# A change to a kernel

A Trainium2 kernel in raw Bass. Each change is traced through the code before it is run; then its result is given, and at the end why.

## The inputs

From the reference program:

~~~python
kernel_name = 'mk_conv_preact_d4_conv_nchw512_r2_dc5b54'
~~~

The reference program's inputs, by name, type and shape:

~~~text
x: float32 [32, 256, 28, 28]
L0_conv_gate_w: float32 [8, 256]
L0_conv_gate_b: float32 [8]
L0_conv_expert_w: float32 [8, 256, 256]
L1_conv_dw_w: float32 [256, 1, 3, 3]
L1_conv_dw_b: float32 [256]
L1_conv_bn1_g: float32 [256]
L1_conv_bn1_b: float32 [256]
L1_conv_bn1_m: float32 [256]
L1_conv_bn1_v: float32 [256]
L1_conv_pw_w: float32 [256, 256, 1, 1]
L1_conv_pw_b: float32 [256]
L1_conv_bn2_g: float32 [256]
L1_conv_bn2_b: float32 [256]
L1_conv_bn2_m: float32 [256]
L1_conv_bn2_v: float32 [256]
L2_conv_Wqkv: float32 [256, 768]
L2_conv_bqkv: float32 [768]
L2_conv_Wln: float32 [256, 256]
L2_conv_bln: float32 [256]
~~~

## The kernel

This version passes the check below. Parts that the changes do not touch are left out, as marked.

~~~python
from contextlib import ExitStack
import concourse.bass as bass
from concourse import mybir
ALU = mybir.AluOpType
ACT = mybir.ActivationFunctionType
F32 = mybir.dt.float32
F32R = mybir.dt.float32r
BF16 = mybir.dt.bfloat16
AX = mybir.AxisListType
P = 128
IMAGES = 32
C = 256
J = C // P
H = W = 28
HW = H * W
HALF = HW // 2
EXPERTS = 8
# ... lines 18 to 20 left out
TOK = 112
M = HW // TOK
BOX_ROWS = 3
STRIPS = 4
SUB = P // STRIPS
PACKED = EXPERTS // STRIPS
GATE_STEPS = 15
XW = HW + 2
UNROLL = 2
STAGES = 7
# ... lines 31 to 38 left out
QUARTER = HW // STRIPS
GN_SQ, GN_VAR, GN_R, GN_DONE = 1, 2, 3, 4
class Image:
# ... lines 42 to 47 left out
    def times(self, per, more=0):
        if self.pair is None:
            return per * self.offset + more
        return self.pair * (per * UNROLL) + (per * self.offset + more)
    @property
    def odd(self):
# ... lines 54 to 61 left out
    def first(self):
# ... lines 63 to 66 left out
class Count:
    def __init__(self, sem, per=1):
        self.sem, self.per = sem, per
    def at(self, image, count=None):
        return image.times(self.per, self.per if count is None else count)
class DmaCount:
    def __init__(self, sems):
        self.sems = sems
    def of(self, image):
        return self.sems[image.odd]
    def at(self, image):
        turn = 16 * (image.offset // 2 + 1)
        return turn if image.pair is None else image.pair * 16 + turn
def build(nc, x, gate_wT, gate_b, expert_rows, mix_pattern, dw_w, channel_params, pw_wT, w_qk, b_qk, w_vT, w_ln, group_mean, ident, out):
    with ExitStack() as ctx:
        def sb(name, shape, dt=F32):
            return ctx.enter_context(nc.sbuf_tensor(name, shape, dt))
        def sem(name):
            return ctx.enter_context(nc.semaphore(name))
        def sig(name, per=1):
            return Count(sem(name), per)
# ... lines 88 to 104 left out
        bn_scale = sb("bn_scale", [P, 2, J])
        bn_shift = sb("bn_shift", [P, 2, J])
        bn_tmp = sb("bn_tmp", [P, 2, J])
        qk_mean = sb("qk_mean", [P, J, 2])
        bqk_mean = sb("bqk_mean", [1, 2])
# ... lines 110 to 117 stand in the diff
        h = sb("h", [P, 2, J, HW])
        x2 = sb("x2", [P, 2, J, HW])
        xn2 = sb("xn2", [P, J, HW])
        xn2_parts = sb("xn2_parts", [P, 2, J, HW], F32R)
        q2 = sb("q2", [P, J, HW])
# ... lines 123 to 125 left out
        q4 = fourth[:, 0:J * HW].rearrange("p (j n) -> p j n", j=J)
        junk = sb("junk", [P, M * C], BF16)
# ... lines 128 to 130 left out
        hq_parts = sb("hq_parts", [P, 2, J, HW], F32R)
        h_parts, q_parts = hq_parts, hq_parts
        x3 = sb("x3", [P, J, HW])
# ... lines 134 to 137 left out
        wv_ln = x2[:, 1].rearrange("p j n -> p (j n)")[:, 0:2 * J * C].rearrange("p (w j n) -> p w j n", w=2, j=J)
# ... lines 139 to 142 left out
        gn_in = sb("gn_in", [P, 4, 4])
        gn_avg = sb("gn_avg", [P, 4, 4])
# ... lines 145 to 148 left out
        gn_r, gn_s = gn_rs[:, 0], gn_rs[:, 1]
# ... lines 150 to 153 left out
        zz = sb("zz", [P, 2, EXPERTS, EXPERTS])
        excess = sb("excess", [P, EXPERTS])
        support = sb("support", [P, 2, EXPERTS])
        tau = sb("tau", [P, 4])
# ... lines 158 to 164 stand in the diff
        ymask = sb("ymask", [P, J])
        k_sum = sb("k_sum", [TOK, M])
        k_eps = sb("k_eps", [TOK, M])
        k_rec = sb("k_rec", [TOK, M])
# ... lines 169 to 174 left out
        conv_ps = ctx.enter_context(nc.psum_tensor("conv_ps", [P, 4, 512], F32))
        tile_ps = ctx.enter_context(nc.psum_tensor("tile_ps", [P, 3, 512], F32))
        small_ps = ctx.enter_context(nc.psum_tensor("small_ps", [P, 512], F32))
        held = {name: sem(f"held_{name}") for name in ("dve", "pool", "sp")}
        def hold(eng, name):
            eng.sem_inc(held[name], 1)
# ... lines 181 to 185 left out
        setup_pe = sem("setup_pe")
        setup_pool = sem("setup_pool")
        bias_moved = sem("bias_moved")
        x_loaded = DmaCount([sem("x_loaded_even"), sem("x_loaded_odd")])
# ... lines 190 to 196 stand in the diff
        mean_column = sig("mean_column")
# ... lines 198 to 204 stand in the diff
        dw_step = [sig(f"dw_step{j}", TAPS) for j in range(J)]
        h_ready = sig("h_ready", J)
        h_over_sum = sig("h_over_sum", J)
        hmask_step = sig("hmask_step")
# ... lines 209 to 212 left out
        y_over_sum = sig("y_over_sum", J)
# ... lines 214 to 253 left out
        x_dram = x.rearrange("b (j p) h w -> b p j (h w)", p=P)
        out_dram = out.rearrange("b (j p) h w -> b p j (h w)", p=P)
        def half(j):
            return slice(j * P, (j + 1) * P)
        def split(tile):
            return tile.rearrange("p (a n) -> p a n", a=2)
# ... lines 260 to 264 left out
        def x3_of(E):
            return x1[:, E.odd] if E.pair is None and E.offset == IMAGES - 1 else x3[:]
        def image_rows(tile):
            return tile.rearrange("p (h w) -> p h w", w=W)
        def conv_banks(j):
            return conv_ps[:, 2 * j:2 * j + 2, 0:HALF]
        def run(eng, step):
            first, last = 8, IMAGES - 2
            for t in range(-1, first):
                step(Image(None, t))
            with eng.Fori(first // UNROLL, last // UNROLL) as pair:
# ... lines 276 to 282 left out
        gate_loads = [
            (gmean[:], group_mean),
            (gate_w_sb[:], gate_wT.rearrange("(j p) k -> p j k", p=P)),
            (gate_b_sb[:], gate_b[None, :].to_broadcast([P, EXPERTS])),
# ... lines 287 to 294 left out
            (dw_sb[:], dw_w.rearrange("(j p) a b c -> p j (a b c)", p=P)),
            (idn[:], ident),
            (pw_raw, pw_wT.rearrange("(j p) o -> p j o", p=P)),
        ]
# ... lines 299 to 305 stand in the diff
                sp.dma_start(dst, src).then_inc(w_loaded, 16)
            for g in range(PACKED):
                for s in range(STRIPS):
                    sp.dma_start(expert_sb[:, g, s, :], expert_rows[:, g, s, :]).then_inc(experts_loaded, 16)
            def step(t):
                Z, E, F = t + 1, t - 4, t - 5
                if Z.active and (Z.pair is not None or Z.offset > 0):
# ... lines 313 to 319 stand in the diff
                    sp.dma_start(out_dram[E.times(1)], x3[:]).then_inc(stored.of(E), 16)
                if F.in_tail:
                    for j in range(J):
                        sp.wait_ge(tail_step.sem, tail_step.at(F - (IMAGES - TAIL), 5 * (j + 1)))
                        sp.dma_start(out_dram[F.offset][:, j, :], x3_of(F)[:, j, :]).then_inc(tail_stored, 16)
            run(sp, step)
            sp.wait_ge(tail_stored, 16 * J * TAIL)
            for last in (Image(None, IMAGES - TAIL - 2), Image(None, IMAGES - TAIL - 1)):
                sp.wait_ge(stored.of(last), stored.at(last))
                for rows in rows_added:
                    sp.wait_ge(rows.of(last), rows.at(last))
        @block.tensor
        def _(pe):
            def setup():
                pe.wait_ge(w_loaded, LOADED)
                for i in range(J):
                    for d in range(J):
                        mm = nc.tensor.matmul(tile_ps[:, 0, i * C:(i + 1) * C], wvT_sb[:, d, half(i)],
                                              wln_sb[:, d, :], start=(d == 0), stop=(d == J - 1))
                mm.then_inc(setup_pe, 1)
                for o in range(J):
                    for d in range(J):
                        mm = nc.tensor.matmul(tile_ps[:, 1, o:o + 1], wln_sb[:, d, half(o)], bv_col[:, d:d + 1],
# ... lines 343 to 346 left out
                for d in range(J):
                    mm = nc.tensor.matmul(tile_ps[:, 2, 0:C], bv_col[:, d:d + 1].to_broadcast([P, P]), wln_sb[:, d, :],
                                          start=(d == 0), stop=(d == J - 1))
                mm.then_inc(setup_pe, 1)
# ... lines 351 to 360 left out
            def group_means(Z, A, C_, E):
                if A.active:
                    pe.wait_ge(gate_step.sem, gate_step.at(A, 4))
                elif A.started:
# ... lines 365 to 370 stand in the diff
                        pe.wait_ge(gn_sums[layer].sem, gn_sums[layer].at(img))
                nc.tensor.matmul(small_ps[:, 0:16], gmean[:], gn_in[:].rearrange("p l n -> p (l n)"), start=True,
                                 stop=True).then_inc(gn_mm.sem, 1)
            def gate_logits(A):
                pe.wait_ge(gn_read.sem, gn_read.at(A))
                pe.wait_ge(gate_step.sem, gate_step.at(A, 3))
                for j in range(J):
                    mm = nc.tensor.matmul(small_ps[:, 0:EXPERTS], ones[:], gate_in[:, j, :], start=(j == 0),
                                          stop=(j == J - 1))
                mm.then_inc(gate_mm.sem, 1)
            def conv_tile(j, parts, first=True, last=True):
                for i, (wt, act) in enumerate(parts):
                    for a in range(2):
                        mm = nc.tensor.matmul(conv_ps[:, 2 * j + a, 0:HALF], wt[:, half(j)],
                                              act[:, a * HALF:(a + 1) * HALF],
                                              start=(first and i == 0), stop=(last and i == len(parts) - 1),
                                              skip_group_check=True)
                return mm
            def by_parts(wt, act):
                return [(wt[:, u, i, :], act[:, v, i, :]) for i in range(J) for u, v in ((0, 0), (0, 1), (1, 0))]
            def to_tokens(b, bank, source):
                for s, m in enumerate(PAIRS[b]):
                    for i in range(J):
                        mm = nc.tensor.transpose(tile_ps[0:TOK, bank, s * C + i * P:s * C + (i + 1) * P],
                                                 source[:, i, m * TOK:(m + 1) * TOK], idn[:])
                return mm
            def key_sums(D):
# ... lines 398 to 401 left out
                for n in range(2 * M):
                    m, strip = n % M, n % STRIPS
                    weight, keys, cols = (k_rec[:, m:m + 1], k2, slice(0, C)) if n < M else (k_rec2[:, m:m + 1], k4, slice(C, 2 * C))
                    mm = nc.tensor.matmul(tile_ps[strip * SUB:(strip + 1) * SUB, KSUM_BANK, cols],
                                          weight.to_broadcast([TOK, SUB]), keys[:, m, :], start=(m < STRIPS),
                                          stop=(m + STRIPS >= M), skip_group_check=True)
                mm.then_inc(ksum_mm.sem, 1)
            def key_norms(E):
                pe.wait_ge(ksum_read.sem, ksum_read.at(E))
                for c in range(J):
                    mm = nc.tensor.matmul(tile_ps[:, KSUM_BANK, c:c + 1], k_rows[:, 1, half(c)], ones[:, 0:1], start=True,
                                          stop=True, skip_group_check=True)
                mm.then_inc(knorm_mm.sem, 1)
            def attention_weights(E):
                pe.wait_ge(kx_lo.sem, kx_lo.at(E))
                pe.wait_ge(ksum_read.sem, ksum_read.at(E))
                for c in range(J):
                    dst = tile_ps[:, ATTN_BANK, c * C:(c + 1) * C]
                    nc.tensor.matmul(dst, k_rows[:, 0, half(c)], bv_ln[:], start=True, stop=False)
                    for i in range(J):
                        for u, v in ((0, 0), (0, 1), (1, 0)):
                            mm = nc.tensor.matmul(dst, kx_parts[:, u, i, half(c)], w_out[:, v, i, :], start=False,
                                                  stop=(i == J - 1 and u == 1))
                mm.then_inc(attn_w_mm.sem, 1)
            def value_out(B, D, E, F, j):
                wait_free((B, x1_ready, j + 1), (D, y_ready, j + 1), (E, q2_ready, j + 1))
                conv_tile(j, by_parts(w_out, xn2_parts), last=False).then_inc(value_mm.sem, 1)
            def attention_out(E, j):
                pe.wait_ge(attn_lo.sem, attn_lo.at(E))
                pe.wait_ge(q_lo.sem, q_lo.at(E))
                conv_tile(j, by_parts(attn_parts, q_parts), first=False).then_inc(attn_mm.sem, 1)
# ... lines 433 to 437 left out
            def keys(D):
                pe.wait_ge(xn2_lo.sem, xn2_lo.at(D))
                before = [[(D - 1, attn_lo, J)], [(D - 1, kx_lo, 1)], [(D - 1, knorm_read, 1)], [(D, k2_ready, 2)]]
                for b in range(4):
                    wait_free(*before[b])
                    for s, m in enumerate(PAIRS[b]):
                        dst = tile_ps[0:TOK, K_BANK[b], s * C:(s + 1) * C]
                        nc.tensor.matmul(dst, ones16[:], bqk16[:, C:2 * C], start=True, stop=False)
                        for i in range(J):
                            for u, v in ((0, 0), (0, 1), (1, 0)):
                                mm = nc.tensor.matmul(dst, xn2_parts[:, u, i, m * TOK:(m + 1) * TOK],
                                                      wqk[:, v, i, C:2 * C], start=False, stop=(i == J - 1 and u == 1))
                    mm.then_inc(k_mm.sem, 1)
# ... lines 451 to 454 left out
            def query_sums(D):
                pe.wait_ge(q4_ready.sem, q4_ready.at(D))
                pe.wait_ge(xT_ready.sem, xT_ready.at(D, 4))
                for j in range(J):
                    for s in range(STRIPS):
                        mm = nc.tensor.matmul(tile_ps[s * SUB:(s + 1) * SUB, Q4_BANK, 0:QUARTER], ones[:, 0:SUB],
                                              q4[:, j, s * QUARTER:(s + 1) * QUARTER], start=(j == 0), stop=(j == J - 1),
                                              skip_group_check=True)
                mm.then_inc(q4_sum.sem, 1)
            def query_scales(D):
                pe.wait_ge(alpha_step.sem, alpha_step.at(D))
                pe.wait_ge(xT_ready.sem, xT_ready.at(D, 6))
                for a in range(2):
                    for s in range(2):
                        row = (2 * a + s) * SUB
                        mm = nc.tensor.matmul(tile_ps[:, ALPHA_BANK[a], s * QUARTER:(s + 1) * QUARTER],
                                              idn[:, row:row + 1].to_broadcast([P, P]), q_alpha[:, 1, :], start=True,
                                              stop=True)
                    mm.then_inc(alpha_mm.sem, 1)
# ... lines 474 to 479 left out
            def mix_experts(A):
                pe.wait_ge(experts_loaded, EXPERTS_LOADED)
                pe.wait_ge(gate_step.sem, gate_step.at(A))
                for g in range(PACKED):
                    for s in range(STRIPS):
                        mm = nc.tensor.matmul(small_ps[s * SUB:(s + 1) * SUB, :], mix_w[:, g, :], expert_sb[:, g, s, :],
# ... lines 486 to 502 stand in the diff
                pe.wait_ge(xT_ready.sem, xT_ready.at(D))
                for i in range(J):
                    for m in range(M):
                        mm = nc.tensor.matmul(tile_ps[:, KX_BANK, i * C:(i + 1) * C], xT[:, m, half(i)], k2[:, m, :],
                                              start=(m == 0), stop=(m == M - 1))
                mm.then_inc(kx_mm.sem, 1)
            def step(t):
                Z, A, B, C_, D, E, F = (t + 1 - n for n in range(STAGES))
                if E.active:
                    value_out(B, D, E, F, 0)
                    key_norms(E)
                    attention_weights(E)
                    value_out(B, D, E, F, 1)
                if A.active:
                    gate_logits(A)
                if t.first:
# ... lines 519 to 535 left out
                if t.first:
# ... lines 537 to 541 left out
                if t.pair is not None or t.offset < IMAGES + STAGES - 3:
                    group_means(Z, A, C_, E)
            run(pe, step)
        @block.vector
        def _(dve):
# ... lines 547 to 551 left out
            def parts_of(dst, source):
                did(nc.vector.tensor_copy(dst[:, 0], source))
                did(nc.vector.tensor_tensor(dst[:, 1], source, dst[:, 0].bitcast(F32), ALU.subtract))
            dve.wait_ge(gate_loaded, GATE_LOADED)
            def setup_weights():
                dve.wait_ge(w_loaded, LOADED)
                for j in range(J):
                    for s in range(2):
                        cols = slice(s * C, (s + 1) * C)
                        did(nc.vector.tensor_reduce(qk_mean[:, j, s:s + 1], wqk_raw[:, j, cols], AX.X, ALU.add))
                        did(nc.vector.tensor_scalar(qk_mean[:, j, s:s + 1], qk_mean[:, j, s:s + 1], 1.0 / C, None, ALU.mult))
                        did(nc.vector.tensor_scalar(wqk_raw[:, j, cols], wqk_raw[:, j, cols], qk_mean[:, j, s:s + 1], None,
                                                    ALU.subtract))
                for s in range(2):
                    cols = slice(s * C, (s + 1) * C)
                    did(nc.vector.tensor_reduce(bqk_mean[:, s:s + 1], bqk_row[:, cols], AX.X, ALU.add))
                    did(nc.vector.tensor_scalar(bqk_mean[:, s:s + 1], bqk_mean[:, s:s + 1], 1.0 / C, None, ALU.mult))
                    did(nc.vector.tensor_scalar(bqk_row[:, cols], bqk_row[:, cols], bqk_mean[:, s:s + 1], None,
                                                ALU.subtract))
                did(nc.vector.tensor_copy(bqk_parts[:, 0, :], bqk_row))
                did(nc.vector.tensor_tensor(bqk_rest[:, 0, :], bqk_row, bqk_parts[:, 0, :], ALU.subtract))
# ... lines 573 to 592 left out
            def variances(A):
# ... lines 594 to 598 left out
                nc.vector.tensor_tensor(gn_sq[:], mean, mean, ALU.mult).then_inc(gn.sem, 1)
                dve.wait_ge(gn.sem, gn.at(A, GN_SQ))
                nc.vector.scalar_tensor_tensor(gn_var[:], mean_sq, GN_EPS, gn_sq[:], ALU.add,
                                               ALU.subtract).then_inc(gn.sem, 1)
            def scales_shifts(A):
                dve.wait_ge(gn_sqrt.sem, gn_sqrt.at(A))
                nc.vector.reciprocal(gn_r, gn_sd[:]).then_inc(gn.sem, 1)
                dve.wait_ge(gn.sem, gn.at(A, GN_R))
                nc.vector.scalar_tensor_tensor(gn_s, gn_avg[:, :, 0:2], -1.0, gn_r, ALU.mult,
                                               ALU.mult).then_inc(gn.sem, 1)
            def box_scale(A, F):
# ... lines 610 to 612 left out
                nc.vector.tensor_scalar(box_rs[:], gn_rs[:, :, 3, :], 1.0 / TAPS, None, ALU.mult).then_inc(box_scaled.sem, 1)
            def gate_logits(A):
                s = gate_step
                dve.wait_ge(gn.sem, gn.at(A))
                nc.vector.scalar_tensor_tensor(pooled[:, 0, :], gn_in[:, 0, 0:2], 1.0 / HW, gn_r[:, 0, :], ALU.mult,
                                               ALU.mult).then_inc(s.sem, 1)
                dve.wait_ge(s.sem, s.at(A, 1))
                nc.vector.tensor_tensor(pooled[:, 1, :], pooled[:, 0, :], gn_s[:, 0, :], ALU.add).then_inc(s.sem, 1)
                dve.wait_ge(s.sem, s.at(A, 2))
                nc.vector.tensor_tensor(gate_in[:], gate_w_sb[:],
                                        pooled[:, 1, :].unsqueeze(2).to_broadcast([P, J, EXPERTS]),
                                        ALU.mult).then_inc(s.sem, 1)
            def sparsemax(A):
                s = gate_step
                dve.wait_ge(gate_mm.sem, gate_mm.at(A))
                nc.vector.tensor_tensor(z[:], small_ps[:, 0:EXPERTS], gate_b_sb[:], ALU.add).then_inc(s.sem, 1)
                dve.wait_ge(s.sem, s.at(A, 4))
                nc.vector.tensor_tensor(zz[:, 0], z[:].unsqueeze(1).to_broadcast([P, EXPERTS, EXPERTS]),
                                        z[:].unsqueeze(2).to_broadcast([P, EXPERTS, EXPERTS]),
                                        ALU.subtract).then_inc(s.sem, 1)
# ... lines 633 to 635 left out
                nc.vector.tensor_reduce(excess[:], zz[:, 1], AX.X, ALU.add).then_inc(s.sem, 1)
                dve.wait_ge(s.sem, s.at(A, 7))
                nc.vector.tensor_scalar(support[:, 0, :], excess[:], 1.0, None, ALU.is_lt).then_inc(s.sem, 1)
                nc.vector.scalar_tensor_tensor(support[:, 1, :], excess[:], 1.0, z[:], ALU.is_lt,
                                               ALU.mult).then_inc(s.sem, 1)
                dve.wait_ge(s.sem, s.at(A, 9))
                nc.vector.tensor_reduce(tau[:, 0:2], support[:], AX.X, ALU.add).then_inc(s.sem, 1)
# ... lines 643 to 645 left out
                nc.vector.scalar_tensor_tensor(tau[:, 3:4], tau[:, 1:2], 1.0, tau[:, 2:3], ALU.subtract,
                                               ALU.mult).then_inc(s.sem, 1)
                dve.wait_ge(s.sem, s.at(A, 12))
                nc.vector.scalar_tensor_tensor(gate[:], z[:], tau[:, 3:4], mix_const[:, 0:EXPERTS], ALU.subtract,
                                               ALU.mult).then_inc(s.sem, 1)
                dve.wait_ge(s.sem, s.at(A, 13))
                nc.vector.tensor_reduce(gate_own[:], gate[:].rearrange("p (g k) -> p g k", g=PACKED), AX.X,
                                        ALU.add).then_inc(s.sem, 1)
# ... lines 654 to 657 left out
                nc.vector.scalar_tensor_tensor(mix_w[:], gate_own[:].unsqueeze(2).to_broadcast([P, PACKED, SUB]), zeros[:],
                                               mix_const[:, EXPERTS:].unsqueeze(1).to_broadcast([P, PACKED, SUB]),
                                               ALU.max, ALU.mult).then_inc(s.sem, 1)
            def depthwise(B, turns):
                for j, tap in TAP_TURNS[turns]:
                    if tap == 0:
                        dve.wait_ge(xpad_ready.sem, xpad_ready.at(B, j + 1))
                        if (B - 2).active:
                            dve.wait_ge(h_lo.sem, h_lo.at(B - 2))
                    acc = h[:, B.odd, j, :].rearrange("p (h w) -> p h w", w=W)
                    view = xpad[:, j, tap // 3:tap // 3 + H, tap % 3:tap % 3 + W]
                    scalar = dw_sb[:, j, tap:tap + 1]
                    if tap == 0:
                        dve.wait_ge(w_loaded, LOADED)
                        ins = nc.vector.tensor_scalar(acc, view, scalar, None, ALU.mult)
                    else:
                        dve.wait_ge(dw_step[j].sem, dw_step[j].at(B, tap))
                        ins = nc.vector.scalar_tensor_tensor(acc, view, scalar, acc, ALU.mult, ALU.add)
                    ins.then_inc(dw_step[j].sem, 1)
            def h_mask(C_):
                dve.wait_ge(h_over_sum.sem, h_over_sum.at(C_))
# ... lines 679 to 681 left out
            def h_low(C_):
                for j in range(J):
                    dve.wait_ge(h_hi.sem, h_hi.at(C_, j + 1))
                    nc.vector.scalar_tensor_tensor(h_parts[:, 1, j, :], h[:, C_.odd, j, :], hmask[:, j:j + 1],
                                                   h_parts[:, 0, j, :].bitcast(F32), ALU.mult,
                                                   ALU.subtract).then_inc(h_lo.sem, 1)
            def make_x2(C_):
                dve.wait_ge(y_ready.sem, y_ready.at(C_))
                dve.wait_ge(y_over_sum.sem, y_over_sum.at(C_))
                nc.vector.tensor_scalar(ymask[:], y_over[:], 0.0, None, ALU.is_gt).then_inc(ymask_step.sem, 1)
                dve.wait_ge(ymask_step.sem, ymask_step.at(C_))
                for j in range(J):
# ... lines 694 to 699 stand in the diff
                for j in range(J):
# ... lines 701 to 707 stand in the diff
                    dve.wait_ge(stored.of(E - 1), stored.at(E - 1))
                for j in range(J):
                    if (E - 1).active:
                        dve.wait_ge(x3pad_ready.sem, x3pad_ready.at(E - 1, j + 1))
                    dve.wait_ge(attn_mm.sem, attn_mm.at(E, j + 1))
                    nc.vector.scalar_tensor_tensor(split(x3_of(E)[:, j, :]), conv_banks(j), b_out[:, j:j + 1],
                                                   split(x2[:, E.odd, j, :]), ALU.add, ALU.add,
                                                   accum_out=gn_in[:, 3, j:j + 1]).then_inc(x3_ready.sem, 1)
            def box_in_tail(F):
                s, turn = tail_step, F - (IMAGES - TAIL)
                for rows in rows_added:
                    last = Image(None, IMAGES - TAIL - 1)
                    dve.wait_ge(rows.of(last), rows.at(last))
                for j in range(J):
# ... lines 722 to 724 left out
                    nc.vector.tensor_tensor(rows[:, 1:1 + H, :], pad[:, 1:1 + H, 0:W], inner, ALU.add).then_inc(s.sem, 1)
                    dve.wait_ge(s.sem, s.at(turn, done + 1))
                    nc.vector.tensor_tensor(rows[:, 1:1 + H, :], rows[:, 1:1 + H, :], pad[:, 1:1 + H, 2:2 + W],
                                            ALU.add).then_inc(s.sem, 1)
                    dve.wait_ge(s.sem, s.at(turn, done + 2))
                    nc.vector.tensor_tensor(inner, rows[:, 0:H, :], rows[:, 1:1 + H, :], ALU.add).then_inc(s.sem, 1)
                    dve.wait_ge(s.sem, s.at(turn, done + 3))
                    nc.vector.tensor_tensor(inner, inner, rows[:, 2:2 + H, :], ALU.add).then_inc(s.sem, 1)
                    dve.wait_ge(s.sem, s.at(turn, done + 4))
                    nc.vector.tensor_tensor(image_rows(out), image_rows(out), inner, ALU.add).then_inc(s.sem, 1)
            def box_row_sums(F):
                dve.wait_ge(x3pad_ready.sem, x3pad_ready.at(F))
                dve.wait_ge(setup_pool, SETUP_POOL)
                if (F - 1).active:
                    for rows in rows_added:
                        dve.wait_ge(rows.of(F - 1), rows.at(F - 1))
                nc.vector.tensor_tensor(*row_operands(0), ALU.add).then_inc(row_step.sem, 1)
                dve.wait_ge(row_step.sem, row_step.at(F, 1))
                nc.vector.tensor_tensor(*row_operands(1), ALU.add).then_inc(row_step.sem, 1)
            def q_low(E):
                for j in range(J):
                    dve.wait_ge(q_hi.sem, q_hi.at(E, j + 1))
                    nc.vector.tensor_tensor(q_parts[:, 1, j, :], q2[:, j, :], q_parts[:, 0, j, :].bitcast(F32),
                                            ALU.subtract).then_inc(q_lo.sem, 1)
# ... lines 749 to 753 left out
            def attention_weights_low(E):
                dve.wait_ge(attn_hi.sem, attn_hi.at(E))
                for c in range(J):
                    nc.vector.scalar_tensor_tensor(attn_parts[:, 1, c, :], tile_ps[:, ATTN_BANK, c * C:(c + 1) * C],
                                                   k_inv[:, 1, c:c + 1], attn_parts[:, 0, c, :].bitcast(F32),
                                                   ALU.mult, ALU.subtract).then_inc(attn_lo.sem, 1)
            def x2_low(D):
                for j in range(J):
                    dve.wait_ge(xn2_hi.sem, xn2_hi.at(D, j + 1))
                    nc.vector.tensor_tensor(xn2_parts[:, 1, j, :], xn2[:, j, :], xn2_parts[:, 0, j, :].bitcast(F32),
                                            ALU.subtract).then_inc(xn2_lo.sem, 1)
            def reciprocal_sums(D):
                dve.wait_ge(k2_ready.sem, k2_ready.at(D))
                nc.vector.tensor_scalar(k_eps[:], k_sum[:], DIV_EPS, None, ALU.add).then_inc(rec_step.sem, 1)
# ... lines 768 to 772 left out
                nc.vector.tensor_tensor(k_rec2[:], k_rec[:], k_rec[:], ALU.mult).then_inc(rec_step.sem, 1)
            def q_scales(D):
                dve.wait_ge(q_root.sem, q_root.at(D))
                nc.vector.tensor_scalar(q_alpha[:, 0, :], q_norm[:], NORM_EPS * DIV_EPS, float(HW) ** 0.5, ALU.max,
                                        ALU.mult).then_inc(alpha_step.sem, 1)
# ... lines 778 to 781 left out
            def scale_q(D):
                for a in range(2):
                    dve.wait_ge(alpha_mm.sem, alpha_mm.at(D, a + 1))
                    tokens = q2[:, :, a * HALF:(a + 1) * HALF]
                    nc.vector.tensor_tensor(tokens, tokens, tile_ps[:, ALPHA_BANK[a], 0:HALF].unsqueeze(1).to_broadcast([P, J, HALF]),
                                            ALU.mult).then_inc(qa_ready.sem, 1)
            def kx_low(E):
                dve.wait_ge(kx_hi.sem, kx_hi.at(E))
                nc.vector.tensor_tensor(kx_parts[:, 1], tile_ps[:, KX_BANK, :].rearrange("p (i c) -> p i c", i=J),
                                        kx_parts[:, 0].bitcast(F32), ALU.subtract).then_inc(kx_lo.sem, 1)
            def step(t):
                Z, A, B, C_, D, E, F = (t + 1 - n for n in range(STAGES))
# ... lines 794 to 802 left out
                    q_low(E)
                if B.active:
                    depthwise(B, slice(0, 1))
                if E.active:
# ... lines 807 to 812 stand in the diff
                    x2_low(D)
                if E.active:
                    make_x3(E)
                if B.active:
                    depthwise(B, slice(1, 3))
                if C_.active:
                    h_mask(C_)
                if F.in_tail:
                    box_in_tail(F)
                elif F.active:
# ... lines 823 to 828 stand in the diff
                    depthwise(B, slice(3, 12))
                if D.active:
                    q_scales(D)
                if C_.active:
                    make_x2(C_)
                if B.active and not D.active:
                    depthwise(B, slice(12, None))
# ... lines 836 to 839 left out
                if B.active and D.active:
                    depthwise(B, slice(12, None))
# ... lines 842 to 845 left out
        def _(act):
# ... lines 847 to 860 left out
            def sum_squares(layer, img, source, ready):
                for j in range(J):
                    act.wait_ge(ready.sem, ready.at(img, j + 1))
                    nc.scalar.activation(junk[:, j * HW:(j + 1) * HW], source[:, j, :], ACT.Square,
                                         accum_out=gn_in[:, layer, 2 + j:3 + j]).then_inc(gn_sums[layer].sem, 1)
            def normalise(A, layer, outs, source, signal):
                act.wait_ge(gn.sem, gn.at(A))
                for j in range(J):
                    nc.scalar.activation(outs[j], source[j], ACT.Identity, bias=gn_s[:, layer, j:j + 1],
                                         scale=gn_r[:, layer, j:j + 1]).then_inc(signal.sem, 1)
            def normalise_x2(A, D):
# ... lines 872 to 874 left out
                normalise(A, 2, [xn2[:, j, :] for j in range(J)], [x2[:, D.odd, j, :] for j in range(J)], xn2_ready)
            def normalise_x3(F):
# ... lines 877 to 880 left out
                act.wait_ge(box_scaled.sem, box_scaled.at(F))
                for j in range(J):
                    nc.scalar.activation(x3pad[:, j, 1:1 + H, 1:1 + W], image_rows(x3_of(F)[:, j, :]),
                                         ACT.Identity, bias=box_rs[:, 1, j:j + 1],
# ... lines 885 to 910 stand in the diff
                elif (D - 1).active:
                    act.wait_ge(attn_mm.sem, attn_mm.at(D - 1))
                act.wait_ge(qa_ready.sem, qa_ready.at(D))
                for j in range(J):
                    nc.scalar.copy(q_parts[:, 0, j, :], q2[:, j, :]).then_inc(q_hi.sem, 1)
            def copy_tokens(D, tiles):
# ... lines 917 to 919 left out
                for m in tiles:
                    act.wait_ge(xT_mm.sem, xT_mm.at(D, m // 2 + 1))
                    nc.scalar.activation(xT[:, m, :], tile_ps[0:TOK, XT_BANK[m // 2], m % 2 * C:(m % 2 + 1) * C],
                                         ACT.Identity, scale=k_rec[:, m:m + 1]).then_inc(xT_ready.sem, 1)
            def key_rows(E):
# ... lines 925 to 927 left out
                nc.scalar.copy(k_rows[:], tile_ps[:, KSUM_BANK, :].rearrange("p (a c) -> p a c", a=2)).then_inc(ksum_read.sem, 1)
            def key_norms(E):
                act.wait_ge(knorm_mm.sem, knorm_mm.at(E))
                nc.scalar.activation(k_norm[:], tile_ps[:, KSUM_BANK, 0:J], ACT.Sqrt, scale=1.0 / SUB).then_inc(knorm_read.sem, 1)
            def fourth_powers(D):
                act.wait_ge(k2_ready.sem, k2_ready.at(D))
                act.wait_ge(q4_sum.sem, q4_sum.at(D))
                nc.scalar.activation(k4[:], k2[:], ACT.Square).then_inc(k4_ready.sem, 1)
            def attention_weights_high(E):
                act.wait_ge(attn_w_mm.sem, attn_w_mm.at(E))
                act.wait_ge(kinv_step.sem, kinv_step.at(E))
                for c in range(J):
                    nc.scalar.activation(attn_parts[:, 0, c, :], tile_ps[:, ATTN_BANK, c * C:(c + 1) * C],
                                         ACT.Identity, scale=k_inv[:, 1, c:c + 1]).then_inc(attn_hi.sem, 1)
            def x2_high(D):
# ... lines 943 to 945 left out
                for j in range(J):
                    nc.scalar.copy(xn2_parts[:, 0, j, :], xn2[:, j, :]).then_inc(xn2_hi.sem, 1)
            def relu_h(B, j):
                act.wait_ge(dw_step[j].sem, dw_step[j].at(B))
                nc.scalar.activation(h[:, B.odd, j, :], h[:, B.odd, j, :], ACT.Relu, bias=bn_shift[:, 0, j:j + 1],
                                     scale=bn_scale[:, 0, j:j + 1]).then_inc(h_ready.sem, 1)
# ... lines 952 to 960 stand in the diff
                if (C_ - 2).active:
                    act.wait_ge(attn_mm.sem, attn_mm.at(C_ - 2))
                for j in range(J):
                    nc.scalar.activation(h_parts[:, 0, j, :], h[:, C_.odd, j, :], ACT.Identity,
                                         scale=hmask[:, j:j + 1]).then_inc(h_hi.sem, 1)
# ... lines 966 to 974 stand in the diff
                    act.wait_ge(x3_ready.sem, x3_ready.at(C_ - 2))
                act.wait_ge(pw_mm.sem, pw_mm.at(C_, j + 1))
                nc.scalar.activation(split(x2[:, C_.odd, j, :]), conv_banks(j), ACT.Relu,
                                     bias=bn_shift[:, 1, j:j + 1],
                                     scale=bn_scale[:, 1, j:j + 1]).then_inc(y_ready.sem, 1)
            def square_k(D, m):
# ... lines 981 to 984 left out
                nc.scalar.activation(k2[:, m, :], tile_ps[0:TOK, K_BANK[m // 2], m % 2 * C:(m % 2 + 1) * C], ACT.Square,
                                     accum_out=k_sum[:, m:m + 1]).then_inc(k2_ready.sem, 1)
            def square_q(D):
                if (D - 1).active:
                    act.wait_ge(q_lo.sem, q_lo.at(D - 1))
                for j in range(J):
                    act.wait_ge(q_mm.sem, q_mm.at(D, j + 1))
                    nc.scalar.activation(split(q2[:, j, :]), conv_banks(j), ACT.Square,
                                         bias=bq_col[:, j:j + 1]).then_inc(q2_ready.sem, 1)
            def fourth_powers_q(D):
                if (D - 1).active:
                    act.wait_ge(ksum_mm.sem, ksum_mm.at(D - 1))
                for j in range(J):
                    act.wait_ge(q2_ready.sem, q2_ready.at(D, j + 1))
                    nc.scalar.activation(q4[:, j, :], q2[:, j, :], ACT.Square).then_inc(q4_ready.sem, 1)
# ... lines 1000 to 1004 left out
            def kx_high(E):
# ... lines 1006 to 1008 left out
                nc.scalar.copy(kx_parts[:, 0], tile_ps[:, KX_BANK, :].rearrange("p (i c) -> p i c", i=J)
                               ).then_inc(kx_hi.sem, 1)
            def step(t):
                Z, A, B, C_, D, E, F = (t + 1 - n for n in range(STAGES))
# ... lines 1013 to 1035 left out
                if C_.active:
                    sum_over_h(C_, 1)
                    h_high(C_)
                if t.first:
                    setup()
# ... lines 1041 to 1048 stand in the diff
                    fourth_powers_q(D)
                if C_.active:
                    relu_y(C_, 0)
                    sum_over_y(C_, 0)
                    relu_y(C_, 1)
# ... lines 1054 to 1057 left out
                if E.active:
                    junk_free((Z, gn_sums[0]))
                    sum_squares(3, E, x3_of(E), x3_ready)
                if D.active:
                    fourth_powers(D)
                if C_.active:
                    junk_free((E, gn_sums[3]), (Z, gn_sums[0]))
# ... lines 1065 to 1070 stand in the diff
                if D.active:
                    q_high(C_, D)
                    kx_high(D)
            run(act, step)
        @block.gpsimd
        def _(pool):
# ... lines 1077 to 1083 left out
            nc.gpsimd.memset(gn_in[:], 0.0).then_inc(setup_pool, 1)
            nc.gpsimd.memset(below[:, 0:1], -DW_BELOW).then_inc(setup_pool, 1)
            nc.gpsimd.memset(below[:, 1:2], -PW_BELOW).then_inc(setup_pool, 1)
            def normalise_x1(A, B, C_):
# ... lines 1088 to 1090 left out
                    for count in dw_step:
                        pool.wait_ge(count.sem, count.at(C_))
                hold(pool, "pool")
                for j in range(J):
                    nc.gpsimd.tensor_scalar(xpad[:, j, 1:1 + H, 1:1 + W],
# ... lines 1096 to 1101 stand in the diff
                for n in range(BOX_ROWS):
                    if n:
                        pool.wait_ge(rows_added[n - 1].of(F), rows_added[n - 1].at(F))
                    hold(pool, "pool")
                    rows = row_sums[:, :, n:n + H, :].rearrange("p j h w -> p j (h w)")
                    pool.dma_start(out_dram[F.times(1)], rows, accum_op=ALU.add).then_inc(rows_added[n].of(F), 16)
            def step(t):
                Z, A, B, C_, D, E, F = (t + 1 - n for n in range(STAGES))
                if B.active:
# ... lines 1111 to 1116 stand in the diff
SETUP_DVE = SETUP_BN + 10 + 2 + 2 + 2 + 3
SETUP_CENTRED = 12 + 6
SETUP_POOL = 10
K_BANK, XT_BANK, KX_BANK = [0, 1, 2, 0], [1, 2, 0, 1], 1
Q4_BANK, ALPHA_BANK, KSUM_BANK, ATTN_BANK = 2, [0, 2], 2, 0
def kernel(x, L0_conv_gate_w, L0_conv_gate_b, L0_conv_expert_w, L1_conv_dw_w, L1_conv_dw_b, L1_conv_bn1_g,
# ... lines 1123 to 1128 left out
    group_mean = ((c[:, None] // GROUP) == (c[None, :] // GROUP)).astype(np.float32) / (GROUP * HW)
# ... lines 1130 to 1160 left out
~~~

## The check

Each version is built for the chip and then run in the instruction-level simulator with its race detector on. The run must end, and the outputs must be finite and agree with the reference within bounds. A version can fail by a data race, a semaphore race, a deadlock, NaN or inf, wrong values, a read of memory that it has not written, or a refusal by the build. The simulator fills memory that was never written with NaN and refuses most reads of bytes that still belong to an earlier tile.

## Change 1, to the kernel above

~~~diff
--- before.py
+++ after.py
@@ -110,8 +110,9 @@
         bq_col = sb("bq_col", [P, J])
         b_out = sb("b_out", [P, J])
         bv_ln = sb("bv_ln", [P, C])
-        x0 = sb("x0", [P, 2, J, XW])
-        mixed = sb("mixed", [P, J * C])
+        x0 = sb("x0", [P, 2, J, HW])
+        x0_parts = sb("x0_parts", [P, 2, J, XW], F32R)
+        mixed_parts = sb("mixed_parts", [P, 2, J * C], F32R)
         mix_w = sb("mix_w", [P, PACKED, SUB])
         x1 = sb("x1", [P, 2, J, HW])
         xpad = sb("xpad", [P, J, PH, PW])
@@ -158,7 +159,7 @@
         gate = sb("gate", [P, EXPERTS])
         gate_own = sb("gate_own", [P, PACKED])
         below = sb("below", [P, 2])
-        over = sb("over", [P, 2, J, HW], BF16)
+        over = sb("over", [P, 2, HW], BF16)
         h_over = sb("h_over", [P, J])
         hmask = sb("hmask", [P, J])
         y_over = sb("y_over", [P, J])
@@ -190,7 +191,7 @@
         stored = DmaCount([sem("stored_even"), sem("stored_odd")])
         rows_added = [DmaCount([sem(f"rows{n}_added_even"), sem(f"rows{n}_added_odd")]) for n in range(BOX_ROWS)]
         gn = sig("gn", GN_DONE)
-        gn_sums = [sig(f"gn_sums{n}", 2 * J if n == 0 else J) for n in range(4)]
+        gn_sums = [sig(f"gn_sums{n}", J) for n in range(4)]
         gn_mm = sig("gn_mm")
         gn_read = sig("gn_read")
         gn_sqrt = sig("gn_sqrt")
@@ -198,7 +199,11 @@
         gate_step = sig("gate_step", GATE_STEPS)
         gate_mm = sig("gate_mm")
         mix_mm = sig("mix_mm")
-        mixed_ready = sig("mixed_ready", J)
+        mixed_hi = sig("mixed_hi", J)
+        mixed_lo = sig("mixed_lo", J)
+        mean_low = sig("mean_low")
+        x0_hi = sig("x0_hi", J)
+        x0_lo = sig("x0_lo", J)
         conv0_mm = sig("conv0_mm", J)
         x1_ready = sig("x1_ready", J)
         xpad_ready = sig("xpad_ready", J)
@@ -299,7 +304,7 @@
         GATE_LOADED, LOADED, EXPERTS_LOADED = 16 * len(gate_loads), 16 * len(loads), 16 * PACKED * STRIPS
         @block.sync
         def _(sp):
-            sp.dma_start(x0[:, 0, :, 0:HW], x_dram[0]).then_inc(x_loaded.sems[0], 16)
+            sp.dma_start(x0[:, 0], x_dram[0]).then_inc(x_loaded.sems[0], 16)
             for dst, src in gate_loads:
                 sp.dma_start(dst, src).then_inc(gate_loaded, 16)
             for dst, src in loads:
@@ -313,7 +318,7 @@
                     if (Z - 2).active:
                         sp.wait_ge(x1_ready.sem, x1_ready.at(Z - 2))
                         hold(sp, "sp")
-                    sp.dma_start(x0[:, Z.odd, :, 0:HW], x_dram[Z.times(1)]).then_inc(x_loaded.of(Z), 16)
+                    sp.dma_start(x0[:, Z.odd], x_dram[Z.times(1)]).then_inc(x_loaded.of(Z), 16)
                 if E.active and not E.in_tail:
                     sp.wait_ge(x3_ready.sem, x3_ready.at(E))
                     hold(sp, "sp")
@@ -365,6 +370,7 @@
                     pe.wait_ge(gn_read.sem, gn_read.at(A))
                 if Z.active:
                     pe.wait_ge(gn_sums[0].sem, gn_sums[0].at(Z))
+                    pe.wait_ge(x0_hi.sem, x0_hi.at(Z))
                 for img, layer, made in ((A, 1, x1_ready), (C_, 2, x2_ready), (E, 3, x3_ready)):
                     if img.active:
                         pe.wait_ge(made.sem, made.at(img))
@@ -486,17 +492,20 @@
                                               start=(g == 0), stop=(g == PACKED - 1), skip_group_check=True)
                 mm.then_inc(mix_mm.sem, 1)
             def mixed_conv(A):
-                pe.wait_ge(mean_column.sem, mean_column.at(A))
-                pe.wait_ge(mixed_ready.sem, mixed_ready.at(A))
+                pe.wait_ge(mean_low.sem, mean_low.at(A))
+                pe.wait_ge(x0_lo.sem, x0_lo.at(A))
+                pe.wait_ge(mixed_lo.sem, mixed_lo.at(A))
                 for j in range(J):
                     wait_free((A - 2, y_ready, j + 1), (A - 1, x1_ready, j + 1))
-                    for i in range(J):
-                        for a in range(2):
-                            more = a
-                            mm = nc.tensor.matmul(conv_ps[:, 2 * j + a, 0:HALF + more],
-                                                  mixed[:, i * C + j * P:i * C + (j + 1) * P],
-                                                  x0[:, A.odd, i, a * HALF:(a + 1) * HALF + more],
-                                                  start=(i == 0), stop=(i == J - 1), skip_group_check=True)
+                    for n, (u, v) in enumerate(((0, 0), (0, 1), (1, 0))):
+                        for i in range(J):
+                            for a in range(2):
+                                width = HALF + 2 * a
+                                mm = nc.tensor.matmul(conv_ps[:, 2 * j + a, 0:width],
+                                                      mixed_parts[:, u, i * C + j * P:i * C + (j + 1) * P],
+                                                      x0_parts[:, v, i, a * HALF:a * HALF + width],
+                                                      start=(n == 0 and i == 0), stop=(u == 1 and i == J - 1),
+                                                      skip_group_check=True)
                     mm.then_inc(conv0_mm.sem, 1)
             def keys_x(D):
                 pe.wait_ge(k2_ready.sem, k2_ready.at(D))
@@ -694,6 +703,17 @@
                     y = x2[:, C_.odd, j, :]
                     nc.vector.scalar_tensor_tensor(y, y, ymask[:, j:j + 1], x1[:, C_.odd, j, :], ALU.mult, ALU.add,
                                                    accum_out=gn_in[:, 2, j:j + 1]).then_inc(x2_ready.sem, 1)
+            def mean_lows(A):
+                dve.wait_ge(mean_column.sem, mean_column.at(A))
+                nc.vector.tensor_tensor(x0_parts[:, 1, :, HW:XW], gn_avg[:, 0, 0:2].unsqueeze(2).to_broadcast([P, J, 2]),
+                                        x0_parts[:, 0, :, HW:XW].bitcast(F32), ALU.subtract).then_inc(mean_low.sem, 1)
+            def mixed_low(A):
+                dve.wait_ge(mixed_hi.sem, mixed_hi.at(A))
+                for i in range(J):
+                    cols = slice(i * C, (i + 1) * C)
+                    nc.vector.scalar_tensor_tensor(mixed_parts[:, 1, cols], small_ps[:, cols], gn_r[:, 0, i:i + 1],
+                                                   mixed_parts[:, 0, cols].bitcast(F32), ALU.mult,
+                                                   ALU.subtract).then_inc(mixed_lo.sem, 1)
             def make_x1(A):
                 if (A - 2).active:
                     dve.wait_ge(x2_ready.sem, x2_ready.at(A - 2))
@@ -701,7 +721,7 @@
                     dve.wait_ge(conv0_mm.sem, conv0_mm.at(A, j + 1))
                     shift = conv_ps[:, 2 * j + 1, HALF:HALF + 1]
                     nc.vector.scalar_tensor_tensor(split(x1[:, A.odd, j, :]), conv_banks(j), shift,
-                                                   split(x0[:, A.odd, j, 0:HW]), ALU.subtract, ALU.add,
+                                                   split(x0[:, A.odd, j, :]), ALU.subtract, ALU.add,
                                                    accum_out=gn_in[:, 1, j:j + 1]).then_inc(x1_ready.sem, 1)
             def make_x3(E):
                 if (E - 1).active and not (E - 1).in_tail:
@@ -807,6 +827,7 @@
                     attention_weights_low(E)
                 if A.active:
                     sparsemax(A)
+                    mean_lows(A)
                 if t.first:
                     setup_weights()
                 if D.active:
@@ -823,6 +844,8 @@
                     box_row_sums(F)
                 if C_.active:
                     h_low(C_)
+                if A.active:
+                    mixed_low(A)
                 if D.active:
                     reciprocal_sums(D)
                 if B.active:
@@ -885,26 +908,32 @@
                                          scale=box_rs[:, 0, j:j + 1]).then_inc(x3pad_ready.sem, 1)
             def mean_columns(A):
                 act.wait_ge(gn_read.sem, gn_read.at(A))
-                nc.scalar.copy(x0[:, A.odd, :, HW], gn_avg[:, 0, 0:2]).then_inc(mean_column.sem, 1)
+                if (A - 1).active:
+                    act.wait_ge(conv0_mm.sem, conv0_mm.at(A - 1))
+                nc.scalar.copy(x0_parts[:, 0, :, HW:XW], gn_avg[:, 0, 0:2].unsqueeze(2).to_broadcast([P, J, 2])
+                               ).then_inc(mean_column.sem, 1)
             def scaled_mix(A):
                 act.wait_ge(gn.sem, gn.at(A))
                 act.wait_ge(mix_mm.sem, mix_mm.at(A))
                 if (A - 1).active:
                     act.wait_ge(conv0_mm.sem, conv0_mm.at(A - 1))
                 for i in range(J):
-                    nc.scalar.activation(mixed[:, i * C:(i + 1) * C], small_ps[:, i * C:(i + 1) * C], ACT.Identity,
-                                         scale=gn_r[:, 0, i:i + 1]).then_inc(mixed_ready.sem, 1)
-            def x0_sum(Z, n):
-                func, first = ((ACT.Square, 2), (ACT.Identity, 0))[n // J]
-                j = n % J
-                if n == 0:
+                    nc.scalar.activation(mixed_parts[:, 0, i * C:(i + 1) * C], small_ps[:, i * C:(i + 1) * C], ACT.Identity,
+                                         scale=gn_r[:, 0, i:i + 1]).then_inc(mixed_hi.sem, 1)
+            def x0_squares(Z, j):
+                if j == 0:
                     act.wait_ge(x_loaded.of(Z), x_loaded.at(Z))
                     if (Z - 1).active:
                         act.wait_ge(gate_step.sem, gate_step.at(Z - 1, 1))
-                if n >= J:
-                    act.wait_ge(gn_sums[0].sem, gn_sums[0].at(Z, n - J + 1))
-                nc.scalar.activation(junk[:, j * HW:(j + 1) * HW], x0[:, Z.odd, j, 0:HW], func,
-                                     accum_out=gn_in[:, 0, first + j:first + j + 1]).then_inc(gn_sums[0].sem, 1)
+                nc.scalar.activation(junk[:, j * HW:(j + 1) * HW], x0[:, Z.odd, j, :], ACT.Square,
+                                     accum_out=gn_in[:, 0, 2 + j:3 + j]).then_inc(gn_sums[0].sem, 1)
+            def x0_high(Z):
+                act.wait_ge(x_loaded.of(Z), x_loaded.at(Z))
+                if (Z - 1).active:
+                    act.wait_ge(conv0_mm.sem, conv0_mm.at(Z - 1))
+                for j in range(J):
+                    nc.scalar.activation(x0_parts[:, 0, j, 0:HW], x0[:, Z.odd, j, :], ACT.Identity,
+                                         accum_out=gn_in[:, 0, j:j + 1]).then_inc(x0_hi.sem, 1)
             def q_high(C_, D):
                 if C_.active:
                     act.wait_ge(pw_mm.sem, pw_mm.at(C_))
@@ -952,9 +981,10 @@
             def sum_over_h(B, j):
                 if (B - 1).active:
                     act.wait_ge(hmask_step.sem, hmask_step.at(B - 1))
-                    act.wait_ge(h_over_sum.sem, h_over_sum.at(B - 1, j + 1))
+                if j or (B - 1).active:
+                    act.wait_ge(h_over_sum.sem, h_over_sum.at(B, j))
                 act.wait_ge(h_ready.sem, h_ready.at(B, j + 1))
-                nc.scalar.activation(over[:, 0, j, :], h[:, B.odd, j, :], ACT.Relu, bias=below[:, 0:1],
+                nc.scalar.activation(over[:, 0, :], h[:, B.odd, j, :], ACT.Relu, bias=below[:, 0:1],
                                      accum_out=h_over[:, j:j + 1]).then_inc(h_over_sum.sem, 1)
             def h_high(C_):
                 act.wait_ge(hmask_step.sem, hmask_step.at(C_))
@@ -966,9 +996,10 @@
             def sum_over_y(C_, j):
                 if (C_ - 1).active:
                     act.wait_ge(ymask_step.sem, ymask_step.at(C_ - 1))
-                    act.wait_ge(y_over_sum.sem, y_over_sum.at(C_ - 1, j + 1))
+                if j or (C_ - 1).active:
+                    act.wait_ge(y_over_sum.sem, y_over_sum.at(C_, j))
                 act.wait_ge(y_ready.sem, y_ready.at(C_, j + 1))
-                nc.scalar.activation(over[:, 1, j, :], x2[:, C_.odd, j, :], ACT.Relu, bias=below[:, 1:2],
+                nc.scalar.activation(over[:, 1, :], x2[:, C_.odd, j, :], ACT.Relu, bias=below[:, 1:2],
                                      accum_out=y_over[:, j:j + 1]).then_inc(y_over_sum.sem, 1)
             def relu_y(C_, j):
                 if (C_ - 2).active:
@@ -1041,8 +1072,8 @@
                 for m in range(M):
                     if D.active:
                         square_k(D, m)
-                    if Z.active and 0 < m <= 2 * J:
-                        x0_sum(Z, m - 1)
+                    if Z.active and 0 < m <= J:
+                        x0_squares(Z, m - 1)
                 if D.active:
                     square_q(D)
                     copy_tokens(D, range(6))
@@ -1065,6 +1096,8 @@
                     sum_squares(2, C_, x2[:, C_.odd], x2_ready)
                 if t.first:
                     act.wait_ge(setup_dve, SETUP_DVE)
+                if Z.active:
+                    x0_high(Z)
                 if A.active:
                     junk_free((C_, gn_sums[2]), (Z, gn_sums[0]))
                     sum_squares(1, A, x1[:, A.odd], x1_ready)
@@ -1096,6 +1129,13 @@
                                             x1[:, B.odd, j, :].rearrange("p (h w) -> p h w", w=W),
                                             gn_r[:, 1, j:j + 1], gn_s[:, 1, j:j + 1], ALU.mult,
                                             ALU.add).then_inc(xpad_ready.sem, 1)
+            def x0_low(Z):
+                for j in range(J):
+                    pool.wait_ge(x0_hi.sem, x0_hi.at(Z, j + 1))
+                    if j == 0:
+                        hold(pool, "pool")
+                    nc.gpsimd.tensor_tensor(x0_parts[:, 1, j, 0:HW], x0[:, Z.odd, j, :], x0_parts[:, 0, j, 0:HW].bitcast(F32),
+                                            ALU.subtract).then_inc(x0_lo.sem, 1)
             def add_rows(F):
                 pool.wait_ge(row_step.sem, row_step.at(F))
                 pool.wait_ge(stored.of(F), stored.at(F))
@@ -1111,6 +1151,8 @@
                     normalise_x1(A, B, C_)
                 if F.active and not F.in_tail:
                     add_rows(F)
+                if Z.active:
+                    x0_low(Z)
             run(pool, step)
 SETUP_PARTS = 12 + 6 + 5
 SETUP_BN = SETUP_PARTS + 2
~~~

### Trace

1. Hunks in order.
- Buffers: `x0` shrinks to HW columns; `mixed` goes; new F32R `x0_parts` [P,2,J,786] and `mixed_parts` [P,2,512], one copy each (index 0 high, 1 low).
- `over` loses its J axis.
- `gn_sums[0]` counts J per image instead of 2J.
- New counts `mixed_hi`, `mixed_lo`, `mean_low`, `x0_hi`, `x0_lo`; `mixed_ready` goes.
- Both x loads write `x0[:, slot]` whole.
- `group_means` also waits `x0_hi.at(Z)`.
- `mixed_conv`: three part products, widths 392 and 394.
- VectorE: new `mean_lows` after `sparsemax`, `mixed_low` after `h_low`; `make_x1` slice.
- ScalarE: `mean_columns`, `scaled_mix` write high parts; `x0_sum` becomes `x0_squares` and `x0_high`.
- `sum_over_h`, `sum_over_y` wait on the previous write of `over`.
- GpSimd: new `x0_low(Z)` at the end of its step.

2. Space, bytes per partition. `x0`: 12576 to 12544 (−32). `x0_parts`: +12576. `mixed` 2048 to `mixed_parts` 4096 (+2048). `over`: 6272 to 3136 (−3136). Net +11456. The total cannot be formed, since several allocations are left out.

3. Shapes in `mixed_conv`. a=0 reads columns 0:392, a=1 reads 392:786, and 786 = XW. A width of 394 fits a 512-column bank. `shift` at column 392 of bank 2j+1 is the product with column 784, the first mean column. `start` falls on n=0, i=0 for each bank, `stop` on u=1 (n=2), i=1, the last matmul there. Products hi·hi, hi·lo, lo·hi match `by_parts`. Indices and flags are consistent.

4. Writers of `x0_parts` before the first read. High 0:784 comes from `x0_high`, high 784:786 from `mean_columns`, low 0:784 from `x0_low`, low 784:786 from `mean_lows`. `mixed_conv` waits `mean_low`, `x0_lo`, `mixed_lo`; each low waits for its high (`mean_column`, `x0_hi`, `mixed_hi`). Every byte read has a writer ordered ahead.

5. Single copy of `x0_parts`: can image Z overwrite what `mixed_conv(Z-1)` still reads? `x0_high(Z)` waits `conv0_mm.at(Z - 1)`: for Z=1 that is 2, for Z=9 it is 18, for Z=31 it is 62, the full count each time. `x0_low(Z)` follows through `x0_hi`. `mean_columns(A)` waits `conv0_mm.at(A - 1)`, and `mean_lows(A)` follows it. `mean_columns(A)` overwrites what `mean_lows(A-1)` read; `mixed_conv(A-1)` waited for `mean_low`, so the `conv0_mm` wait covers that too. `mixed_parts` is guarded by the same wait in `scaled_mix`.

6. Reload of `x0` slot Z.odd waits `x1_ready.at(Z - 2)`. New reader `x0_low(Z-2)` precedes `mixed_conv(Z-2)`, then `make_x1(Z-2)`. The chain holds. `x0_low` sees the load through `x0_hi`, whose producer waited `x_loaded`.

7. `gn_in[:, 0, 0:2]`, now written by `x0_high(Z)`. Earlier readers: `group_means` of the previous step and VectorE `gate_logits(Z-1)` (gate step 1). `conv0_mm(Z-1)` lies behind `mix_experts`, which waits for all 15 gate steps, and `x0_squares(Z, 0)` keeps its own `gate_step.at(Z - 1, 1)` wait. The reader `group_means` waits `x0_hi.at(Z)`: 2 for image 0, 64 for image 31. Ordered on both sides.

8. `gn_sums[0]` counts: two increments per image, per = 2; `at(Z)` = 2(Z+1). The removed wait ordered Identity after Square on `junk`; the Identity write no longer goes there. `junk_free((Z, gn_sums[0]))` still meets the last Z write to `junk`.

9. `over`. `h_over_sum.at(B, j)` = 2B + j: image 0, j=0 no wait; j=1 waits 1; image 1, j=0 waits 2; image 31, j=1 waits 63. Each equals the count of earlier writes, so each write follows the last. The y side is the same arithmetic. This needs calls in the order j=0, j=1; the printed `sum_over_h(C_, 1)` and `sum_over_y(C_, 0)` fit it, the other two calls are left out.

10. Deadlock in one step t. ScalarE `x0_high(Z)` waits `conv0_mm(A)`, which needs `mixed_lo(A)` from VectorE, `x0_lo(A)` from GpSimd's previous step, and `mean_low(A)`. `mixed_low(A)` needs `scaled_mix(A)`, and it blocks `reciprocal_sums(D)`, `q_scales(D)`, `make_x2(C_)` behind it. A cycle arises if `scaled_mix` sits behind a ScalarE wait on those. It is not in the printed part from `sum_over_h(C_, 1)` onward; its call and PE's middle order (519–541) are partly left out. GpSimd `x0_low(Z)` waits on ScalarE only, and nothing ahead of `x0_high(Z)` in the printed lines needs it. At t=−1 only Z=0 is active, and its waits are loads. The printed lines form no cycle.

11. `small_ps` has a new reader: `mixed_low(A)` reads columns 0:512 on VectorE. Against ScalarE: it waits `mixed_hi.at(A)`, both ScalarE reads done, so no two engines share the bank. Against PE: can `group_means(Z, A, ...)` overwrite columns 0:16 first? It waits `x1_ready.at(A)`, behind `conv0_mm(A)`, behind `mixed_lo.at(A)`. For A=31, Z inactive, that wait remains. `gate_logits(A+1)` waits `gn_read`, later still. Closed by `pe.wait_ge(mixed_lo.sem, mixed_lo.at(A))`.

12. `gn_r[:, 0]` in `mixed_low`: written by `scales_shifts(A)`; `scaled_mix` waits `gn.at(A)` and `mixed_low` waits for it. The next write follows the next `group_means`, behind `mixed_lo`. `gn_avg[:, 0, 0:2]` in `mean_lows`: ordered after `gn_read(A)` through `mean_column`; the next write follows `gn_mm`, behind `conv0_mm(A)` and `mean_low`. Its writer's lines are left out.

13. Operand legality. ScalarE and VectorE writes into F32R tiles are ordinary SBUF writes; `mixed_low` has one PSUM tensor input, within the limit that the Trainium skill page "PSUM — Partial Sum Buffer" gives. `x0_low` touches SBUF only, as GpSimd requires. Three of the new forms are a GpSimd `tensor_tensor` with an F32R output, an activation with F32R output plus `accum_out`, and an F32R matmul 394 wide. The Trainium skill does not say whether the build accepts these; they stay open.

14. Values. Does the accumulated sum see rounded highs? The Trainium skill page "ScalarE activation tables: per-element evaluation and per-set limits" says the accumulator adds the fp32 results, so the mean is of full values. Low parts are source minus high; only lo·lo is dropped. The GpSimd neighbours: `x0_low` j=0 and j=1 touch disjoint j slices, each core on its own partitions, and share nothing with `add_rows` or `xpad`.

15. Weighing. No printed line gives a race, a miscount or a cycle. Open points, in the order they would be met: 11456 more bytes of SBUF against an unknown total, partly offset by the shrunk `over`; the three F32R forms of step 13 at build; the unseen engine orders of step 10. The riskiest new access is the overwrite of the single `x0_parts` by `x0_high(Z)`, closed by `act.wait_ge(conv0_mm.sem, conv0_mm.at(Z - 1))`. The forecast is a pass, with a build refusal the likeliest alternative.

Verdict before the run: it passes the check (chance of passing: 62 in 100).

### Result

The version passed the check. It also gave the right result on a Trainium2 chip.

## Why change 1 passed

A near version failed with a data race:

~~~text
PsumBankConflict: PSUM bank conflict (core 0): DVE READ(small_ps) and the earlier Activation READ(small_ps) both use PSUM bank 7, partitions 0-31, and nothing orders them: the earlier instruction is Activation instruction #22 and engine DVE is only synchronized with Activation instructions through #21.
Prior Instruction I-6175 : ACT Activation out=[dt.float32r@mixed_parts_set+256:[[1024, 128], [1, 256]]] in=[dt.float32@small_ps_set+256:[[512, 128], [1, 256]], 0, dt.float32@gn_rs_set+1:[[16, 128], [1, 1]], 0] func=ActivationFunctionType.Identity  update:S[mixed_hi]++1
[cut]
~~~

From that version to this one:

~~~diff
--- before.py
+++ after.py
@@ -709,6 +709,6 @@
                                         x0_parts[:, 0, :, HW:XW].bitcast(F32), ALU.subtract).then_inc(mean_low.sem, 1)
             def mixed_low(A):
+                dve.wait_ge(mixed_hi.sem, mixed_hi.at(A))
                 for i in range(J):
-                    dve.wait_ge(mixed_hi.sem, mixed_hi.at(A, i + 1))
                     cols = slice(i * C, (i + 1) * C)
                     nc.vector.scalar_tensor_tensor(mixed_parts[:, 1, cols], small_ps[:, cols], gn_r[:, 0, i:i + 1],
~~~

The change holds because every new buffer and the new reader of `small_ps` are ordered by counts. The weakest place is `small_ps`: 512 fp32 columns, one PSUM bank. ScalarE's `scaled_mix` reads it in two halves, and VectorE's new `mixed_low` reads it again.

The rule comes from the Trainium skill page "PSUM — Partial Sum Buffer": two engines on one bank and quadrant collide, reads against reads and disjoint columns included. The message applies the same rule.

The line that keeps it right is `dve.wait_ge(mixed_hi.sem, mixed_hi.at(A))` ahead of the loop. It asks for 2(A+1), both ScalarE reads, before VectorE's first read.

The near version waited `mixed_hi.at(A, i + 1)` inside the loop, so i=0 needed only 2A+1. That orders the data in `mixed_parts`, but not the bank. The message's prior instruction I-6175 reads `small_ps_set+256`, writes `mixed_parts_set+256` and increments `mixed_hi`: the i=1 activation, #22, with VectorE synchronized only through #21. The VectorE instruction is cut from the message; it is likely the i=0 `scalar_tensor_tensor` on columns 0:256. By the skill page, such an overlap raises a collision error and gives wrong reads; the near version on a chip is not run.

The single `x0_parts` is guarded by `act.wait_ge(conv0_mm.sem, conv0_mm.at(Z - 1))`; a version without it is not run.

The trace in hindsight. The forecast was right. Step 11 decided it: `mixed_hi.at(A)` covers both ScalarE reads of `small_ps`. Step 15 ranked `x0_parts` riskiest; the near version broke at `small_ps`.

Step 10 is false in "its waits are loads": for Z=0, `x0_low` waits `x0_hi` at 1 and 2, and `group_means` waits `gn_sums[0]` and `x0_hi` at 2. No cycle follows. Step 15 is false in "partly offset by the shrunk `over`": the 11456 bytes of step 2 are already net of the 3136 that `over` gives back.

The counts 11456, 394, 62, 63 and 64 recompute.

The result settles the SBUF space, the three F32R forms of step 13 and the unseen engine orders. Left-out lines carried step 8 (`junk_free`), step 9 (call order), step 10 (`scaled_mix` call, PE order) and step 12 (writer of `gn_avg`).

To carry over. When a change adds a second engine reading a PSUM tile that fits one bank, check that its first read waits for the other engine's last access to that bank and quadrant. A wait per column slice orders the data and still leaves the bank shared.
